# A change to a kernel

A Trainium2 kernel in raw Bass. Each change is traced through the code before it is run; then its result is given, and at the end why.

## The inputs

From the reference program:

~~~python
kernel_name = 'mk_macaron_d1_jaxref_r8_122c66'
~~~

The reference program's inputs, by name, type and shape:

~~~text
L0_attn_x: float32 [4, 512, 512]
L0_attn_Wq: float32 [512, 4096]
L0_attn_Wk: float32 [512, 1024]
L0_attn_Wv: float32 [512, 1024]
L0_attn_Wo: float32 [4096, 512]
L0_attn_bo: float32 [512]
L0_ffn_Wq: float32 [64, 512]
L0_ffn_Wr: float32 [48, 64]
L0_ffn_aux_keys: float32 [128, 64]
L0_ffn_aux_values: float32 [128, 512]
L0_ffn_Wvd: float32 [32, 512]
L0_ffn_Wvu: float32 [512, 32]
L0_ffn_Wu1: float32 [128, 512]
L0_ffn_bu1: float32 [128]
L0_ffn_Wu2: float32 [1, 128]
L0_ffn_bu2: float32 [1]
L0_ffn_gate_w1: float32 []
L0_ffn_gate_bias: float32 []
L0_ffn_log_rel: float32 [128]
~~~

## The kernel

This version passes the check below. Parts that the changes do not touch are left out, as marked.

~~~python
from contextlib import ExitStack
import concourse.bass as bass
from concourse import mybir
ALU = mybir.AluOpType
ACT = mybir.ActivationFunctionType
F32 = mybir.dt.float32
BF16 = mybir.dt.bfloat16
F16 = mybir.dt.float16
AX_X = mybir.AxisListType.X
P = 128
B, T, C = 4, 512, 512
NT = B * T // P
TB = T // P
CC = C // P
G, HG, D = 8, 4, 128
SCALE = float(D) ** -0.5
BOT, RDIM, NSLOT, VB = 64, 48, 128, 32
# ... lines 18 to 21 left out
SELECTED = -3e38
NROPE = 4
BYACT = range(6, 11)
# ... lines 25 to 40 left out
PE_A = {6: [("QRY", 0, 0)], 7: [("SCR", 0, 0)], 9: [("SCR", 0, 1)], 10: [("HID", 0, 0)], 12: [("HOUT", 0, 0), ("ET", 0, 0)],
        18: [("AUX", 0, 0), ("AUX", 0, 1)], 20: [("AUX", 0, 2), ("AUX", 0, 3)]}
PE_B = {15: [("QRY", 1, 0)], 16: [("SCR", 1, 0)], 22: [("SCR", 1, 1)], 28: [("HID", 1, 0)], 30: [("ET", 1, 0), ("HOUT", 1, 0)]}
# ... lines 44 to 83 left out
HEAD = ([("LT", 0, 0, i) for i in range(4)] + [("QRY", 0, 0, 0), ("SCR", 0, 0, 0), ("SCR", 0, 0, 1), ("HID", 0, 0, 0), ("HOUT", 0, 0, 0),
        ("ET", 0, 0, 0), ("MEAN", 0, 0, 0)] + [("AUX", 0, 0, i) for i in range(4)] + [("LT", 1, 0, i) for i in range(4)])
FIRST = [("V", 0, 0, 0), ("K", 0, 0, 0), ("Q", 0, 0, 0), ("Q", 0, 1, 0)]
LAST = [("O", NU - 2, 2, 0), ("O", NU - 2, 3, 0)] + [("O", NU - 1, i, 0) for i in range(4)]
APART = (1, B - 1, 3)
# ... lines 89 to 97 stand in the diff
        n, h = divmod(s, HG)
        out = out + queries_of(n, h) + side(PE_A, PE_B, s) + rest_of(n, h)
    return out + LAST
RING = ring()
BANK = {t: i % 4 for i, t in enumerate(RING)}
BEFORE = {t: RING[i - 4] if i >= 4 else None for i, t in enumerate(RING)}
holds = {BANK[t]: t for t in RING[-4:]}
for t_, k_ in TAIL:
    BANK[t_] = k_
# ... lines 107 to 113 stand in the diff
          3: [(2, "Q0"), (0, "W1"), (0, "W2")]}
HEAD_ITEMS = ([(0, k) for k in ("K", "Q0", "V", "Q1", "Q2", "Q3", "W0", "W1", "W2", "W3")]
              + [(1, k) for k in PIECES])
STAGED = [(1, k) for k in PIECES]
# ... lines 118 to 136 left out
def macaron_kernel(nc: bass.Bass, x, wqkv, wo, bo, cosq, sinq, cosk, sink,
# ... lines 138 to 140 left out
    with ctx:
        def sb(name, shape, dt):
            return ctx.enter_context(nc.sbuf_tensor(name, shape, dt))
# ... lines 144 to 147 left out
        X = sb("X", [P, NT, C], F32)
        XT = sb("XT", [P, 2, 2 * CC, T], F16)
# ... lines 150 to 171 left out
        ones = sb("ones", [P, P], F32)
        bob = sb("bob", [P, C], F32)
        st = sb("st", [P, 3, NT, 6], F32)
        mv = sb("mv", [P, 3, NT, 2], F32)
        rstd, nw = (sb(n, [P, 3, NT], F32) for n in ("rstd", "nw"))
        lvar = sb("lvar", [P, 3, NT], F32)
        z1, z2, zm = sb("z1", [P, TB], F32), sb("z2", [P, TB], F32), sb("zm", [P, TB], F32)
        s1, s2, dm = sb("s1", [P, 2, NT], F32), sb("s2", [P, 2, NT], F32), sb("dm", [P, 2, NT], F32)
        xa, xb = sb("xa", [P, 3, NT], F32), sb("xb", [P, 3, NT], F32)
        hb = sb("hb", [P, 2, C], F32)
        hl = sb("hl", [P, 2 * C], F16)
        fwq = oTf[:, 0:C]
        fvalT = oTf[:, C:2 * C].rearrange("p (c n) -> p c n", c=CC)
        fwvuT = oTf[0:VB, 2 * C:3 * C]
        fwu1T = oTf[:, 3 * C:4 * C].rearrange("p (c n) -> p c n", c=CC)
# ... lines 187 to 192 stand in the diff
        lrb = sb("lrb", [P, NSLOT], F32)
        rk = sb("rk", [RDIM, NSLOT], F32)
        u1T = sb("u1T", [VB, NSLOT], F32)
        wq2 = sb("wq2", [P, CC, 2 * BOT], F16)
        bh, bl = sb("bh", [P, 2 * NSLOT], BF16), sb("bl", [P, 2 * NSLOT], F16)
        qfh, qfl = sb("qfh", [P, T], F16), sb("qfl", [P, T], F16)
# ... lines 199 to 201 left out
        lv, nv = sb("lv", [P, 2, NT], F32), sb("nv", [P, 2, NT], F32)
        lsum, lmean = sb("lsum", [P, 2], F32), sb("lmean", [P, 2], F32)
        gl, gv = sb("gl", [P, 2, NT], F32), sb("gv", [P, 2, NT], F32)
        gt, gt2, gt3 = (sb(n, [P, NT], F32) for n in ("gt", "gt2", "gt3"))
        rsc = sb("rsc", [P, TB, NSLOT], F32)
        mr = sb("mr", [P, TB, NSLOT], F32)
        asc = sb("asc", [P, 2, TB, NSLOT], F32)
        m8 = sb("m8", [P, TB, 8], F32)
        mnr, sm, gs = sb("mnr", [P, 2, NT], F32), sb("sm", [P, 2, NT], F32), sb("gs", [P, 2, NT], F32)
        e0h, e0l = sb("e0h", [P, T], BF16), sb("e0l", [P, T], F16)
        rawf = raw[:, :, :].rearrange("p r n -> p (r n)")
        XF = rawf[:, 0:2 * C * CC // 2].bitcast(F16).rearrange("p (m t) -> p m t", m=2 * CC)
# ... lines 214 to 216 left out
        SC = pb("SC", [P, 3, T], F32)
        PV = pb("PV", [P, T], F32)
        SCf = SC[:, :, :].rearrange("p b n -> p (b n)")
        ld_x = {n: sem(f"ld_x{n}") for n in (0, 2, 4, 8, 12)}
        ld_fr, ld_fq, ld_fu, ld_fv, ld_fs = sem("ld_fr"), sem("ld_fq"), sem("ld_fu"), sem("ld_fv"), sem("ld_fs")
# ... lines 222 to 228 left out
        fs_pe, fs_act, fs_dve, fu_lo = sem("fs_pe"), sem("fs_act"), sem("fs_dve"), sem("fu_lo")
# ... lines 230 to 234 left out
        (q_ps, q_hi, q_lo, u_ps, u_g, u_l, u_d, g_lv, g_ln, g_sum, g_ps, g_mean, r_sc, r_use, r_mn, r_e, r_t, r_hi, r_lo,
         r_aux, r_gs, r_xd) = (
            [sem(f"{n}{f}") for f in range(2)]
            for n in ("q_ps", "q_hi", "q_lo", "u_ps", "u_g", "u_l", "u_d", "g_lv", "g_ln", "g_sum", "g_ps", "g_mean", "r_sc", "r_use",
                      "r_mn", "r_e", "r_t", "r_hi", "r_lo", "r_aux", "r_gs", "r_xd"))
# ... lines 240 to 254 left out
        def bank(task):
            k = BANK[task]
            if k < 4:
                return PJ[:, k, :]
            return SC[:, k - 4, :] if k < 7 else PV[:, :]
        def score_bank(f, bb, i):
            if f == 0 and bb == 0 and i % 2:
                return SC[:, 1 + i // 2, 0:2 * NSLOT]
            if (f, bb, i) == APART:
                return bank(("SCT", f, bb, i))[:, 0:2 * NSLOT]
# ... lines 265 to 270 stand in the diff
            if apart(f, bb):
                return bank(("QRY", f, bb, 0))[:, 0:2 * P]
            return bank(("QRY", f, bb, 0))
        def query_columns(f, bb, j):
            return slice(2 * P * j, 2 * P * (j + 1)) if apart(f, bb) else slice(0, T)
        def query_tiles(f, bb, j):
            return 4 * bb + (2 * j + 2 if apart(f, bb) else 4)
# ... lines 278 to 284 stand in the diff
            return n - len([m for m in odd if m < n])
        def consumed(task):
            kind, a, bb, i = task
            if kind in ("Q", "K"):
# ... lines 289 to 293 left out
            if kind == "LT":
                return ln_lo[a], (0 if a < 2 else 4 * bb) + i + 1
            if kind == "QRY":
                return q_lo[a], 4 * bb + (2 if apart(a, bb) else 4)
# ... lines 298 to 306 stand in the diff
                return u_d[a], bb + 1
            if kind == "ET":
                return r_lo[a], 4 * bb + 4
            if kind == "MEAN":
# ... lines 311 to 317 left out
        def weight_slot(kind, n):
            if kind[0] == "W":
                return wosp[:, n % 2, int(kind[1]), :, :]
            return wsp[:, PIECES.index(kind), :, :]
        def made_slot(kind, n):
            if (n, kind) not in STAGED:
                return weight_slot(kind, n)
            k = PIECES.index(kind)
# ... lines 326 to 331 left out
        def kept_at(kind, n):
            return kept[n % G, KINDS.index(kind), :, :, :]
        def raw_source(kind, n):
            if kind[0] == "W":
                return wo[n % G, :, int(kind[1]), :]
            return wqkv[n % G, :, PIECES.index(kind), :, :].rearrange("p c d -> p (c d)")
# ... lines 338 to 347 left out
        def xt_of(k, bb):
            both = XF if k == 2 else XT[:, bb % 2, :, :]
            return both[:, 0:CC, :], both[:, CC:2 * CC, :]
# ... lines 351 to 356 left out
        def halves_of(k, i):
            if i % 2:
                return hl[:, :]
            return asc[:, 0 if k < 2 else 1, :, :].rearrange("p t n -> p (t n)").bitcast(F16)
        turns = {"hl": [], 0: [], 1: []}
        hb_users = ([], [])
        for s_ in range(NS):
            for _, k_, b_, i_ in side(SP_A, SP_B, s_):
                turns[staging(k_, i_)].append((k_, b_, i_))
                hb_users[i_ % 2].append((k_, b_, i_))
        def landed(k, bb, i):
            where = staging(k, i)
            return ln_x[where], 16 * (turns[where].index((k, bb, i)) + 1)
# ... lines 370 to 377 left out
        def _(sp):
# ... lines 379 to 385 left out
            for dst, src in ((fwrT[:, :], f_wrT), (fkeyT[:, :], f_keyT), (fwr[:, :], f_wr)):
                sp.dma_start(dst, src).then_inc(ld_fr, 16)
# ... lines 388 to 390 left out
            for dst, src in ((fvalT, f_valT.rearrange("(c p) n -> p c n", p=P)),
                             (fwvdT[:, :, :], f_wvdT.rearrange("(c p) n -> p c n", p=P)), (fwvuT, f_wvuT)):
                sp.dma_start(dst, src).then_inc(ld_fv, 16)
# ... lines 394 to 416 left out
            def turn_normal(k, bb, i):
                both = XF if k == 2 else XT[:, bb % 2, :, :]
# ... lines 419 to 430 left out
                sp.dma_start_transpose(both[:, :, lo_slice(i)], halves_of(k, i)).then_inc(ln_x[staging(k, i)], 16)
# ... lines 432 to 435 left out
            for dst, src in ((ck[:, :], cosk), (sk[:, :], sink), (cq[:, :], cosq), (sq[:, :], sinq),
                             (bob[:, :], bo.to_broadcast([P, C]))):
                sp.dma_start(dst, src).then_inc(ld_t, 16)
# ... lines 439 to 464 left out
        def _(pool):
# ... lines 466 to 468 left out
            nc.gpsimd.memset(ones[:, :], 1.0).then_inc(cst0, 1)
# ... lines 470 to 484 left out
            def normal_lo(k, bb, i):
                both = halves_of(k, i)
# ... lines 487 to 515 left out
            def out_lo(s):
# ... lines 517 to 528 left out
                for c in parts(1):
                    ins = nc.gpsimd.tensor_tensor(oTl[:, n % 2, h, c], of[:, s % 2, c], oTh[:, n % 2, h, c], ALU.subtract)
                ins.then_inc(o_lo, 1)
            pool.wait_ge(ld_fu, 16)
            pool.wait_ge(fs_act, prepared("act", "wu1"))
            nc.gpsimd.tensor_tensor(ul[:, :, :], fwu1T, uh[:, :, :], ALU.subtract).then_inc(fu_lo, 1)
            pool.wait_ge(x_ab[0], 1)
            pool.wait_ge(r_mn[0], 2)
            for n in range(4):
                nc.gpsimd.tensor_scalar(X[:, n, :], X[:, n, :], xa[:, 0, n:n + 1], xb[:, 0, n:n + 1], ALU.mult,
                                        ALU.add).then_inc(x_up[0], 1)
            pool.wait_ge(r_mn[0], 4)
# ... lines 541 to 555 left out
            for s in range(NS):
# ... lines 557 to 559 left out
                for _, m, idx, _ in queries_of(n, h):
# ... lines 561 to 566 left out
                for kind, m, _, _ in rest_of(n, h):
# ... lines 568 to 572 left out
                    weight_low(ITEM[it])
            def aux_add(n):
                pool.wait_ge(x_up[2], n + 1)
                pool.wait_ge(r_xa[1], n // 2 + 1)
# ... lines 577 to 582 stand in the diff
        def _(act):
            roots, totals = [0], [0]
            for n in (0, 2):
                act.dma_start(X[:, n:n + 2, :], x_v[:, n:n + 2, :]).then_inc(ld_x[n], 16)
            for dst, src in ((lrb[:, :], f_lr.to_broadcast([P, NSLOT])), (bu1[:, :], f_bu1), (wu2T[:, :], f_wu2T),
                             (bu2[:, :], f_bu2.to_broadcast([P, 1])), (gw[:, :], f_gw.to_broadcast([P, 1])),
                             (gb[:, :], f_gb.to_broadcast([P, 1]))):
                act.dma_start(dst, src).then_inc(ld_fs, 16)
            LOGS = "natural_log_exp_and_others"
            def root(k, call, c0, c1):
# ... lines 593 to 597 left out
                nc.scalar.activation(rstd[:, k, c], lvar[:, k, c], ACT.Exp, scale=-0.5).then_inc(ln_sd[k], 1)
            def turned_hi(k, bb, i):
                hi, _ = xt_of(k, bb)
# ... lines 601 to 607 left out
                nc.scalar.copy(hi[:, :, lo_slice(i)], bank(("LT", k, bb, i)).rearrange("p (c t) -> p c t", c=CC)
                               ).then_inc(ln_hi[k], 1)
            def normal_hi(k, bb, i):
                f = 0 if k < 2 else 1
                act.wait_ge(ln_h[k], 4 * bb + i + 1)
                if i == 0:
                    used = bb + 1 if k == 1 else bb
                    if used:
                        act.wait_ge(r_t[f], 4 * used)
                where = staging(k, i)
                j = turns[where].index((k, bb, i))
# ... lines 619 to 621 left out
            def base(k, bb, i):
# ... lines 623 to 625 left out
                nc.scalar.activation(X[:, n, :], X[:, n, :], ACT.Identity, bias=xb[:, k, n:n + 1],
                                     scale=xa[:, k, n:n + 1]).then_inc(x_up[k], 1)
            def query_hi(f, bb, j=0):
                act.wait_ge(q_ps[f], query_tiles(f, bb, j))
                k = QUERIES.index((f, bb))
                if k and j == 0:
                    f_, b_ = QUERIES[k - 1]
                    act.wait_ge(r_sc[f_], 4 * b_ + 4)
                c = query_columns(f, bb, j)
                nc.scalar.copy(qfh[:, c], query_bank(f, bb, j)).then_inc(q_hi[f], 2 if apart(f, bb) else 4)
            def gelu(f, bb, loaded=False):
# ... lines 637 to 642 left out
                nc.scalar.activation(gT[:, :], bank(("HID", f, bb, 0)), ACT.Gelu_apprx_tanh,
# ... lines 644 to 648 left out
            def exps_ffn(f, bb, tiles=range(TB)):
                act.wait_ge(r_mn[f], 4 * bb + tiles[-1] + 1)
                for i in tiles:
                    n = 4 * bb + i
                    nc.scalar.activation(asc[:, f, i, :], asc[:, f, i, :], ACT.Exp, bias=mnr[:, f, n:n + 1],
                                         scale=-1.0, accum_out=sm[:, f, n:n + 1]).then_inc(r_e[f], 1)
            def e_hi(f, bb, tiles=range(TB)):
                act.wait_ge(r_t[f], 4 * bb + tiles[-1] + 1)
                if f == 0 and bb:
                    act.wait_ge(r_aux[0], 4 * bb)
                c = slice(tiles[0] * P, (tiles[-1] + 1) * P)
                nc.scalar.copy(e_of(f, bb)[0][:, c], bank(("ET", f, bb, 0))[:, c]).then_inc(r_hi[f], len(tiles))
            def gate_exp(j, c0, c1):
                act.wait_ge(g_ex, j + 1)
                nc.scalar.activation(gt2[:, c0:c1], gt[:, c0:c1], ACT.Exp, scale=-1.0).then_inc(g_exd, 1)
# ... lines 664 to 675 left out
            def value_hi(n):
                act.wait_ge(s_v, n + 1)
                nc.scalar.copy(vh[:, n % 2, :, :],
                               bank(("V", n, 0, 0)).rearrange("p (a d) -> p a d", a=TB)).then_inc(v_hi, 1)
# ... lines 680 to 689 left out
            def exps(s):
                par = s % 2
                for k, tiles in enumerate(SBANKS):
                    act.wait_ge(d_min, 3 * s + k + 1)
                    for i in tiles:
                        pt = p[:, par, SOFF[i]:SOFF[i] + (i + 1) * P]
                        ins = nc.scalar.activation(pt, pt, ACT.Exp, bias=mn[:, par, i:i + 1], scale=-1.0,
                                                   accum_out=rs[:, par, i:i + 1])
                    ins.then_inc(a_exp, 1)
            def p_hi(s):
# ... lines 700 to 703 left out
                for i in range(TB):
                    w = (i + 1) * P
                    nc.scalar.activation(phl[:, par, high(i, 0):high(i, i) + 1:3, :],
                                         p[:, par, SOFF[i]:SOFF[i] + w].rearrange("p (k t) -> p k t", t=P), ACT.Copy,
                                         scale=ri[:, par, i:i + 1]).then_inc(a_ph, 1)
            def total(n, func, sums_):
# ... lines 710 to 713 left out
                nc.scalar.activation(t2[:, j % NROPE, :], X[:, n, :], func, bias=X[:, n, 0:1], scale=-1.0,
# ... lines 715 to 725 left out
            act.wait_ge(fs_pe, prepared("pe", "rk"))
            nc.scalar.copy(rk[:, :], SC[0:RDIM, 0, 0:NSLOT]).then_inc(fs_act, 1)
            act.wait_ge(ld_fq, 16)
            nc.scalar.activation(t1[:, 0, :], fwq, ACT.Abs, accum_out=fql[:, 0:1]).then_inc(fs_act, 1)
            turned_hi(0, 0, 0)
            act.wait_ge(fs_dve, prepared("dve", "wq scales"))
            nc.scalar.activation(t1[0:BOT, 1, :], fwq[0:BOT, :], ACT.Copy, scale=fqr[0:BOT, 0:1]).then_inc(fs_act, 1)
            turned_hi(0, 0, 1)
            act.wait_ge(fs_pe, prepared("pe", "wqT"))
            nc.scalar.copy(wq2[:, :, 0:BOT], SC[:, 2, 0:CC * BOT].rearrange("p (c d) -> p c d", c=CC)).then_inc(fs_act, 1)
# ... lines 736 to 743 stand in the diff
            query_hi(0, 0, 1)
            sums(BYACT[0])
            sums(BYACT[1])
            act.wait_ge(ld_fs, 96)
            gelu(0, 0)
            exps_ffn(0, 0, (0, 1))
            act.wait_ge(fs_pe, prepared("pe", "v2"))
            nc.scalar.copy(v2h[:, :], PV[:, :]).then_inc(fs_act, 1)
# ... lines 752 to 765 left out
            root(0, 1, 4, NT)
# ... lines 767 to 775 left out
            for s in range(NS):
# ... lines 777 to 781 left out
                for _, m, idx, _ in queries_of(n, h):
# ... lines 783 to 800 left out
                for kind, m, _, _ in rest_of(n, h):
# ... lines 802 to 807 left out
            def tail_sigmoid(j, c0, c1):
                c = slice(c0, c1)
                act.wait_ge(g_ex, j + 1)
                nc.scalar.activation(gt2[:, c], gt[:, c], ACT.Exp, scale=-1.0).then_inc(g_act, 1)
# ... lines 812 to 814 left out
                nc.scalar.activation(gt2[:, c], gt2[:, c], ACT.Exp, scale=-1.0).then_inc(g_exd, 1)
# ... lines 816 to 818 left out
            bb = B - 1
            def squares(i):
                n = 4 * bb + i
                act.wait_ge(o_add, 4 * (NU - 1) + i + 1)
# ... lines 823 to 829 stand in the diff
                nc.scalar.activation(t1[:, n // 2 % NROPE, :], bank(("AUX", 1, n // 4, n % 4)), ACT.Copy,
                                     scale=gs[:, 1, n:n + 1]).then_inc(r_xa[1], 1)
            for i in range(3):
                squares(i)
# ... lines 834 to 846 left out
            gelu(1, bb, True)
            tail_sigmoid(9, 0, 12)
            exps_ffn(1, bb, (0, 1))
            exps_ffn(1, bb, (2,))
# ... lines 851 to 861 stand in the diff
        def _(dve):
            chain = [0]
            def link(ins):
                chain[0] += 1
# ... lines 866 to 869 left out
            def variance(k, c0, c1):
                tiles = [n for n in range(c0, c1) if k or n not in BYACT]
                dve.wait_ge(ln_m[k], c1 - 4 if k == 1 else (c1 - len(BYACT) if k == 0 and c1 == NT else c1))
                for n in tiles:
                    ins = nc.vector.bn_aggr(mv[:, k, n, :], st[:, k, n, :])
                ins.then_inc(ln_v[k], 1)
            def deviation(k, call, c0, c1):
# ... lines 877 to 879 left out
                link(nc.vector.tensor_tensor(nw[:, k, c], rstd[:, k, c], rstd[:, k, c], ALU.mult))
                link(nc.vector.scalar_tensor_tensor(out=nw[:, k, c], in0=var, scalar=EPS, in1=nw[:, k, c],
                                                    op0=ALU.add, op1=ALU.mult))
                link(nc.vector.tensor_scalar(nw[:, k, c], nw[:, k, c], -0.5, 1.5, ALU.mult, ALU.add))
                link(nc.vector.tensor_tensor(rstd[:, k, c], rstd[:, k, c], nw[:, k, c], ALU.mult))
            def base_factors(k, c0, c1):
                c = slice(c0, c1)
                nc.vector.tensor_scalar(xa[:, k, c], rstd[:, k, c], 0.5, 1.0, ALU.mult, ALU.add)
                nc.vector.scalar_tensor_tensor(out=xb[:, k, c], in0=mv[:, k, c, 0], scalar=-0.5,
                                               in1=rstd[:, k, c], op0=ALU.mult, op1=ALU.mult).then_inc(x_ab[k], 1)
            def normal(k, bb, i):
# ... lines 891 to 894 left out
                elif not by_pe(k, bb):
                    users = hb_users[i % 2]
                    j = users.index((k, bb, i))
# ... lines 898 to 900 left out
                nc.vector.tensor_scalar(normal_of(k, bb, i), X[:, n, :], mv[:, k, n, 0:1], rstd[:, k, n:n + 1],
                                        ALU.subtract, ALU.mult).then_inc(ln_h[k], 1)
            def turned_lo(k, bb, i):
                hi, lo = xt_of(k, bb)
                dve.wait_ge(ln_hi[k], (0 if k < 2 else 4 * bb) + i + 1)
                nc.vector.tensor_tensor(lo[:, :, lo_slice(i)],
                                        bank(("LT", k, bb, i)).rearrange("p (c t) -> p c t", c=CC),
# ... lines 908 to 946 stand in the diff
                dve.wait_ge(u_l[f], bb + 1)
                nc.vector.tensor_scalar(gl[:, f, 4 * bb:4 * bb + 4], bank(("HOUT", f, bb, 0))[:, 0:TB], bu2[:, 0:1],
                                        None, ALU.add).then_inc(u_d[f], 1)
            def e_lo(f, bb, tiles=range(TB)):
                eh, el = e_of(f, bb)
                dve.wait_ge(r_hi[f], 4 * bb + tiles[-1] + 1)
                c = slice(tiles[0] * P, (tiles[-1] + 1) * P)
                nc.vector.tensor_tensor(el[:, c], bank(("ET", f, bb, 0))[:, c], eh[:, c], ALU.subtract
                                        ).then_inc(r_lo[f], len(tiles))
            def variance_logs(f):
# ... lines 957 to 959 left out
                nc.vector.tensor_tensor(gv[:, f, :], mv[:, k, :, 1], nv[:, f, :], ALU.mult).then_inc(g_lv[f], 1)
# ... lines 961 to 963 left out
            def log_mean(f):
                dve.wait_ge(g_ps[f], 1)
                w = TAU_HIGH - TAU_LOW
                nc.vector.tensor_scalar(lmean[:, f:f + 1], bank(("MEAN", f, 0, 0))[:, 0:1], 2 * w / (B * T), 2 * w * 1e-6,
                                        ALU.mult, ALU.add).then_inc(g_mean[f], 1)
                dve.wait_ge(g_mean[f], 1)
                link(nc.vector.reciprocal(lmean[:, f:f + 1], lmean[:, f:f + 1]))
                link(nc.vector.tensor_scalar(nv[:, f, :], lv[:, f, :], lmean[:, f:f + 1], -TAU_LOW / w, ALU.mult, ALU.add))
# ... lines 972 to 979 left out
            def gate_2(f, c0, c1):
                c = slice(c0, c1)
                link(nc.vector.scalar_tensor_tensor(out=gt3[:, c], in0=gt2[:, c], scalar=2.5 / (TAU_HIGH - TAU_LOW),
                                                    in1=nv[:, f, c], op0=ALU.mult, op1=ALU.add))
                link(nc.vector.tensor_scalar(gt3[:, c], gt3[:, c], 0.0, 1.0, ALU.max, ALU.min))
                link(nc.vector.tensor_scalar(gt[:, c], gt3[:, c], gw[:, 0:1], gb[:, 0:1], ALU.mult, ALU.add))
                nc.vector.tensor_scalar_max(gt[:, c], gt[:, c], -40.0).then_inc(g_ex, 1)
            def gate_3(c0, c1):
                c = slice(c0, c1)
                link(nc.vector.scalar_tensor_tensor(out=gt3[:, c], in0=gt2[:, c], scalar=EARLY_EXIT, in1=gt2[:, c],
                                                    op0=ALU.is_ge, op1=ALU.mult))
# ... lines 991 to 993 left out
            def scales(f, c0, c1):
                c = slice(c0, c1)
                nc.vector.scalar_tensor_tensor(out=gs[:, f, c], in0=sm[:, f, c], scalar=0.5, in1=gt3[:, c],
# ... lines 997 to 1003 stand in the diff
                                               in1=X[:, n, :], op0=ALU.mult, op1=ALU.add).then_inc(r_xd[f], 1)
            def rope(kind, n, idx):
                r = rope_index(kind, n, idx)
# ... lines 1007 to 1014 left out
                q = bank((kind, n, idx, 0))
                nc.vector.tensor_tensor(t1[:, j, :], q, c_[:, :], ALU.mult)
                nc.vector.tensor_tensor(t2[0:H, j, :], q[H:P, :], s_[0:H, :], ALU.mult)
                nc.vector.tensor_tensor(t2[H:P, j, :], q[0:H, :], s_[H:P, :], ALU.mult).then_inc(rope_mul, 1)
            def weight_low(r):
# ... lines 1020 to 1024 left out
                nc.vector.tensor_tensor(w[:, 1, :], raw[:, r % NRAW, :], w[:, 0, :].bitcast(BF16), ALU.subtract
                                        ).then_inc(w_lo, 1)
            def rope_total(r):
                dve.wait_ge(rope_mul, r + 1)
                nc.vector.tensor_tensor(t1[:, r, :], t1[:, r, :], t2[:, r, :], ALU.add).then_inc(rope_sum, 1)
            def rope_low(r, hi, lo):
                dve.wait_ge(rope_hi, r + 1)
                nc.vector.tensor_tensor(lo, t1[:, r, :], hi, ALU.subtract).then_inc(rope_lo, 1)
            def value_lo(n):
                dve.wait_ge(v_hi, n + 1)
                nc.vector.tensor_tensor(vl[:, n % 2, :, :], bank(("V", n, 0, 0)).rearrange("p (a d) -> p a d", a=TB),
                                        vh[:, n % 2, :, :], ALU.subtract).then_inc(v_lo, 1)
            def project_add(n, i):
# ... lines 1038 to 1043 left out
                nc.vector.tensor_tensor(X[:, t, :], bank(("O", n, i, 0)), X[:, t, :], ALU.add).then_inc(o_add, 1)
# ... lines 1045 to 1047 left out
            def minima(s):
# ... lines 1049 to 1051 left out
                for k, tiles in enumerate(SBANKS):
                    dve.wait_ge(s_sc, 3 * s + k + 1)
                    for i in tiles:
                        w = (i + 1) * P
                        ins = nc.vector.tensor_tensor_reduce(
                            out=p[:, par, SOFF[i]:SOFF[i] + w], in0=SCf[:, SOFF[i]:SOFF[i] + w],
                            in1=maskw[:, T - w:T], scale=1.0, scalar=3e38, op0=ALU.add, op1=ALU.min,
                            accum_out=mn[:, par, i:i + 1])
                    ins.then_inc(d_min, 1)
            def p_lo(s, i):
# ... lines 1062 to 1064 left out
                nc.vector.scalar_tensor_tensor(
                    out=phl[:, par, low(i, 0):low(i, i) + 1, :], in0=p[:, par, SOFF[i]:SOFF[i] + w].rearrange("p (k t) -> p k t", t=P),
                    scalar=ri[:, par, i:i + 1], in1=phl[:, par, high(i, 0):high(i, i) + 1:3, :], op0=ALU.mult,
                    op1=ALU.subtract).then_inc(d_pl, 1)
# ... lines 1069 to 1072 left out
            def moments_of_sums():
                c = slice(BYACT[0], BYACT[-1] + 1)
                dve.wait_ge(a_tot, 2 * len(BYACT))
                link(nc.vector.tensor_scalar(s1[:, 0, c], s1[:, 0, c], 1.0 / C, None, ALU.mult))
                nc.vector.tensor_tensor(mv[:, 0, c, 0], X[:, c, 0], s1[:, 0, c], ALU.subtract)
                link(nc.vector.tensor_tensor(dm[:, 0, c], s1[:, 0, c], s1[:, 0, c], ALU.mult))
                nc.vector.scalar_tensor_tensor(out=mv[:, 0, c, 1], in0=s2[:, 0, c], scalar=1.0 / C, in1=dm[:, 0, c],
                                               op0=ALU.mult, op1=ALU.subtract).then_inc(ln_v[0], 1)
            def aux_first(i):
                dve.wait_ge(r_aux[0], i + 1)
                dve.wait_ge(x_up[0], i + 1)
                dve.wait_ge(r_gs[0], 1)
                nc.vector.scalar_tensor_tensor(out=X[:, i, :], in0=bank(("AUX", 0, 0, i)), scalar=gs[:, 0, i:i + 1],
                                               in1=X[:, i, :], op0=ALU.mult, op1=ALU.add,
                                               accum_out=s1[:, 1, i:i + 1]).then_inc(r_xd[0], 1)
            def variance_of_squares():
                c = slice(0, 4)
                dve.wait_ge(r_xd[0], 4)
                link(nc.vector.tensor_scalar(mv[:, 1, c, 0], s1[:, 1, c], 1.0 / C, None, ALU.mult))
                link(nc.vector.tensor_tensor(dm[:, 1, c], X[:, c, 0], mv[:, 1, c, 0], ALU.subtract))
                link(nc.vector.tensor_tensor(dm[:, 1, c], dm[:, 1, c], dm[:, 1, c], ALU.mult))
                dve.wait_ge(a_tot, 2 * len(BYACT) + 4)
                nc.vector.scalar_tensor_tensor(out=mv[:, 1, c, 1], in0=s2[:, 1, c], scalar=1.0 / C, in1=dm[:, 1, c],
                                               op0=ALU.mult, op1=ALU.subtract).then_inc(ln_v[1], 1)
            def query_factors():
# ... lines 1098 to 1103 stand in the diff
                                        wq2[:, :, 0:BOT], ALU.subtract).then_inc(fs_dve, 1)
            def score_weights_lo():
# ... lines 1106 to 1112 stand in the diff
            variance(0, 0, 4)
            deviation(0, 0, 0, 4)
            normal(0, 0, 0)
            normal(0, 0, 1)
# ... lines 1117 to 1123 left out
            turned_lo(0, 0, 3)
            score_weights_lo()
            query_lo(0, 0, 0)
            query_lo(0, 0, 1)
# ... lines 1128 to 1134 stand in the diff
            arrived(4)
            arrived(5)
            dve.wait_ge(fs_pe, prepared("pe", "u1T"))
            nc.vector.tensor_copy(u1T[:, :], SC[0:VB, 0, 0:NSLOT]).then_inc(fs_dve, 1)
# ... lines 1139 to 1145 left out
            for n in range(13, NT):
                moments(0, n)
            variance(0, 4, NT)
# ... lines 1149 to 1153 left out
            dve.wait_ge(fs_act, prepared("act", "v2"))
            nc.vector.tensor_tensor(v2l[:, :], PV[:, :], v2h[:, :], ALU.subtract).then_inc(fs_dve, 1)
# ... lines 1156 to 1161 left out
            scales(0, 0, 4)
            for i in range(4):
                aux_first(i)
            variance_of_squares()
# ... lines 1166 to 1170 left out
            deviation(0, 1, 4, NT)
            base_factors(0, 4, NT)
# ... lines 1173 to 1186 left out
            for s in range(NS):
# ... lines 1188 to 1202 left out
                for stage, k, bb, i in side(DVE_A, DVE_B, s):
# ... lines 1204 to 1213 left out
                    if stage == "scr":
                        take_scores(k, bb, (2 * i, 2 * i + 1))
# ... lines 1216 to 1226 left out
                    if stage == "g3":
# ... lines 1228 to 1230 left out
                        scales(0, 4 * bb, 4 * bb + 4)
# ... lines 1232 to 1236 left out
                for kind, m, idx, _ in rest_of(n, h):
# ... lines 1238 to 1245 left out
            for _, n, i, _ in LAST[:2]:
                project_add(n, i)
            bb = B - 1
            def project_last(i):
# ... lines 1250 to 1252 left out
                nc.vector.scalar_tensor_tensor(out=X[:, t, :], in0=bank(("O", n, i, 0)), scalar=1.0, in1=X[:, t, :],
                                               op0=ALU.mult, op1=ALU.add, accum_out=z1[:, i:i + 1]).then_inc(o_add, 1)
            def variance_of_squares(i0, i1):
                i, c = slice(i0, i1), slice(4 * bb + i0, 4 * bb + i1)
                dve.wait_ge(o_add, 4 * (NU - 1) + i1)
                link(nc.vector.tensor_scalar(mv[:, 2, c, 0], z1[:, i], 1.0 / C, None, ALU.mult))
                link(nc.vector.tensor_tensor(zm[:, i], X[:, c, 0], mv[:, 2, c, 0], ALU.subtract))
                link(nc.vector.tensor_tensor(zm[:, i], zm[:, i], zm[:, i], ALU.mult))
                dve.wait_ge(a_z, i1)
                nc.vector.scalar_tensor_tensor(out=mv[:, 2, c, 1], in0=z2[:, i], scalar=1.0 / C, in1=zm[:, i],
                                               op0=ALU.mult, op1=ALU.subtract).then_inc(ln_v[2], 1)
            gate_1(1, 0, 12, 3)
            inverse_sums(1, 0, 12, 3)
            project_last(0)
            project_last(1)
            project_last(2)
            variance_of_squares(0, 2)
# ... lines 1270 to 1277 stand in the diff
            base_factors(2, 12, NT)
            turned_lo(2, bb, 0)
            turned_lo(2, bb, 1)
            turned_lo(2, bb, 2)
            turned_lo(2, bb, 3)
            variance_logs(1)
            query_lo(1, bb, 0)
# ... lines 1285 to 1291 stand in the diff
            log_mean(1)
            select(0, 1)
            dve.wait_ge(g_exd, 9)
            gate_2(1, 0, 12)
            select(2)
            dve.wait_ge(g_exd, 10)
# ... lines 1298 to 1318 stand in the diff
            mm = nc.tensor.matmul
            def mm3(out_, lh, ll, rh, rl, start, stop):
                mm(out_, lh, rh, start=start, stop=False)
                mm(out_, lh, rl, start=False, stop=False)
                return mm(out_, ll, rh, start=False, stop=stop)
# ... lines 1324 to 1331 left out
            def turn_tile(k, bb, i):
                free(("LT", k, bb, i))
                pe.wait_ge(ln_h[k], 4 * bb + i + 1)
                src, dst = normal_of(k, bb, i), bank(("LT", k, bb, i))
                for c in range(CC):
                    ins = nc.tensor.transpose(dst[:, lo_slice(c)], src[:, lo_slice(c)], ident[:, :])
                ins.then_inc(ln_t[k], 1)
            def query(f, bb, j=0):
                free(("QRT" if j else "QRY", f, bb, j))
                hi, lo = xt_of(2 * f, bb)
                for t in range(2 * j, 2 * j + 2) if apart(f, bb) else range(TB):
                    turned(2 * f, bb, t)
                cols = query_columns(f, bb, j)
                for c in range(CC):
                    mm(query_bank(f, bb, j), wq2[:, c, :], hi[:, c, cols], start=c == 0, stop=False)
                    ins = mm(query_bank(f, bb, j), wq2[:, c, :], lo[:, c, cols], start=False, stop=c == CC - 1)
                ins.then_inc(q_ps[f], 2 if apart(f, bb) else 4)
            def score_tiles(f, bb, j):
                free(("SCR", f, bb, j))
                pe.wait_ge(q_lo[f], query_tiles(f, bb, j))
                for t in range(2):
# ... lines 1353 to 1360 stand in the diff
                for i in range(TB):
                    turned(2 * f, bb, i)
                for c in range(CC):
                    ins = mm3(bank(("HID", f, bb, 0)), uh[:, c, :], ul[:, c, :], hi[:, c, :], lo[:, c, :],
                              c == 0, c == CC - 1)
                ins.then_inc(u_ps[f], 1)
            def hidden_out(f, bb):
                free(("HOUT", f, bb, 0))
                pe.wait_ge(u_g[f], bb + 1)
                for i in range(TB):
                    ins = mm(bank(("HOUT", f, bb, 0))[:, i:i + 1], gT[:, lo_slice(i)], wu2T[:, :], start=True, stop=True)
                ins.then_inc(u_l[f], 1)
            def mean(f):
                free(("MEAN", f, 0, 0))
                pe.wait_ge(g_sum[f], 1)
                mm(bank(("MEAN", f, 0, 0))[:, 0:1], ones[:, :], lsum[:, f:f + 1], start=True, stop=True).then_inc(g_ps[f], 1)
            def turn_e(f, bb):
                free(("ET", f, bb, 0))
                for i in range(TB):
                    pe.wait_ge(r_e[f], 4 * bb + i + 1)
                    nc.tensor.transpose(bank(("ET", f, bb, 0))[:, lo_slice(i)], asc[:, f, i, :], ident[:, :]
                                        ).then_inc(r_t[f], 1)
            def auxiliary(f, bb, i):
                free(("AUX", f, bb, i))
                eh, el = e_of(f, bb)
                pe.wait_ge(r_lo[f], 4 * bb + i + 1)
                mm3(bank(("AUX", f, bb, i)), eh[:, lo_slice(i)], el[:, lo_slice(i)], v2h[:, :], v2l[:, :],
                    True, True).then_inc(r_aux[f], 1)
            def ffn_task(task):
# ... lines 1390 to 1394 left out
                if kind == "SCR":
# ... lines 1396 to 1402 left out
                if kind == "ET":
                    turn_e(k, bb)
                if kind == "AUX":
# ... lines 1406 to 1414 left out
            def project_out(n, idx, heads):
                ts = lo_slice(idx)
                for h in heads:
                    wh, wl = halves(f"W{h}", n)
                    ins = mm3(bank(("O", n, idx, 0)), oTh[:, n % 2, h, ts], oTl[:, n % 2, h, ts], wh, wl,
                              h == 0, h == HG - 1)
                return ins
            def project_values(n, tiles):
# ... lines 1423 to 1477 left out
            def scores(s):
                n, h = divmod(s, HG)
                pe.wait_ge(rope_lo, rope_index("Q", n, h) + 1)
                for k, tiles in enumerate(SBANKS):
                    if s > 0:
                        pe.wait_ge(d_min, 3 * s + k - 2)
                    for i in tiles:
                        w = (i + 1) * P
                        ts = lo_slice(i)
# ... lines 1487 to 1493 left out
            mm(SC[0:RDIM, 0, 0:NSLOT], fwrT[:, :], fkeyT[0:BOT, :], start=True, stop=True).then_inc(fs_pe, 1)
            pe.wait_ge(fs_act, prepared("act", "rk"))
            mm(SC[:, 1, 0:NSLOT], fwr[:, :], rk[:, :], start=True, stop=True).then_inc(fs_pe, 1)
# ... lines 1497 to 1499 left out
            pe.wait_ge(fs_act, prepared("act", "wq rows"))
# ... lines 1501 to 1505 left out
            pe.wait_ge(fs_dve, prepared("dve", "wq"))
            query(0, 0, 0)
            query(0, 0, 1)
            pe.wait_ge(fs_dve, prepared("dve", "b1"))
# ... lines 1510 to 1517 left out
            pe.wait_ge(ld_fs, 96)
            ffn_task(("HOUT", 0, 0, 0))
            pe.wait_ge(fs_dve, prepared("dve", "u1T"))
            mm(PV[:, :], u1T[:, :], fwvuT, start=True, stop=True).then_inc(fs_pe, 1)
            ffn_task(("ET", 0, 0, 0))
            ffn_task(("MEAN", 0, 0, 0))
            pe.wait_ge(fs_dve, prepared("dve", "v2"))
# ... lines 1525 to 1564 left out
def kernel(**inputs):
# ... lines 1566 to 1570 left out
    wq = a["L0_attn_Wq"].reshape(CC, P, G, HG, D)[..., perm].transpose(2, 1, 3, 0, 4)
# ... lines 1572 to 1600 left out
~~~

## The check

Each version is built for the chip and then run in the instruction-level simulator with its race detector on. The run must end, and the outputs must be finite and agree with the reference within bounds. A version can fail by a data race, a semaphore race, a deadlock, NaN or inf, wrong values, a read of memory that it has not written, or a refusal by the build. The simulator fills memory that was never written with NaN and refuses most reads of bytes that still belong to an earlier tile. The race detector takes semaphore waits and drains, with what follows from them, as order. Queue order serves between TensorE's matmuls and transposes, except in the row-tile case below; on another engine it does not order a compute instruction's write after an earlier compute instruction's read, whatever the distance. It also counts as data races, when nothing orders them, two engines on one PSUM bank and 32-partition quadrant, reads included; two matmuls from different row tiles of one tiling mode into one bank and quadrant; and two Pool instructions in which different Q7 cores both read or both write the same 16 partitions, the cores being counted from each operand's start partition. A wait on an engine's compute instruction covers its earlier compute instructions. Most reads of SBUF or PSUM bytes last written under another tensor's name are refused, padding included.

## Change 1, to the kernel above

~~~diff
--- before.py
+++ after.py
@@ -89,9 +89,9 @@
 TAIL = ([(("AUX", 1, 0, i), 4 + i) for i in range(4)] + [(("LT", 2, 3, i), i) for i in range(4)]
         + [(("QRY", 1, 3, 0), 0), (("QRT", 1, 3, 1), 1), (("SCR", 1, 3, 0), 2), (("MEAN", 1, 0, 0), 0), (("SCR", 1, 3, 1), 3),
            (("SCT",) + APART, 1), (("HID", 1, 3, 0), 0), (("HOUT", 1, 3, 0), 2)]
-        + [(("AUX", 1, 1, n - 4), n) for n in (4, 5, 6)] + [(("ET", 1, 3, 0), 1)]
-        + [(("AUX", 1, n // 4, n % 4), k) for n, k in ((7, 7), (8, 3), (9, 0), (10, 2), (11, 4), (12, 5), (13, 6), (14, 7),
-                                                       (15, 3))])
+        + [(("AUX", 1, n // 4, n % 4), k) for n, k in ((5, 5), (7, 7), (4, 4))] + [(("ET", 1, 3, 0), 1)]
+        + [(("AUX", 1, n // 4, n % 4), k) for n, k in ((6, 6), (8, 0), (9, 3), (11, 5), (10, 2), (12, 4), (13, 7), (14, 6),
+                                                       (15, 0))])
 def ring():
     out = HEAD + FIRST
     for s in range(NS):
@@ -107,7 +107,7 @@
     BEFORE[t_] = holds.get(k_, ("ATT", NS - 1, 0, 0))
     holds[k_] = t_
 PREPARED = {"pe": ["rk", "rmat", "wqT", "u1T", "v2"], "act": ["rk", "wq sums", "wq rows", "wq", "b0", "b1", "wu1", "v2"],
-            "dve": ["wq scales", "wq", "b0", "b1", "u1T", "v2"]}
+            "dve": ["wq scales", "b scales", "lr2", "wq", "b0", "b1", "u1T", "v2"]}
 def prepared(engine, what):
     return PREPARED[engine].index(what) + 1
 REFILL = {0: [(1, "Q1"), (-1, "W3")], 1: [(1, "Q2"), (1, "V")], 2: [(1, "Q3"), (2, "K"), (0, "W0")],
@@ -187,6 +187,8 @@
         fwr, fwrT = sb("fwr", [RDIM, 2 * BOT], F32), sb("fwrT", [BOT, RDIM], F32)
         fkeyT = sb("fkeyT", [2 * BOT, NSLOT], F32)
         fql, fqs, fqr = (sb(n, [P, 1], F32) for n in ("fql", "fqs", "fqr"))
+        fqb = sb("fqb", [P, 2], F32)
+        lr2 = sb("lr2", [1, 2 * NSLOT], F32)
         fwvdT = sb("fwvdT", [P, CC, VB], F32)
         bu1, wu2T = sb("bu1", [P, 1], F32), sb("wu2T", [P, 1], F32)
         bu2, gw, gb = sb("bu2", [P, 1], F32), sb("gw", [P, 1], F32), sb("gb", [P, 1], F32)
@@ -265,6 +267,8 @@
             return bank(("SCR", f, bb, i // 2))[:, 2 * NSLOT * (i % 2):2 * NSLOT * (i % 2 + 1)]
         def apart(f, bb):
             return (f, bb) in ((0, 0), (1, B - 1))
+        def taken(f, bb):
+            return 4 * (bb - 1 if f == 0 else bb)
         def query_bank(f, bb, j):
             if j and apart(f, bb):
                 return PV[:, 0:2 * P] if f == 0 else bank(("QRT", f, bb, 1))[:, 0:2 * P]
@@ -278,7 +282,10 @@
         QUERIES = [(0, 0), (0, 1), (0, 2), (1, 0), (0, 3), (1, 1), (1, 2), (1, 3)]
         def rope_index(kind, n, idx):
             return 5 * n if kind == "K" else 5 * n + idx + 1
-        odd = [1, 3, 5]
+        odd = [1, 3, 5, 7, 9, 11]
+        PRODUCTS = [4 * t[2] + t[3] for t, _ in TAIL if t[0] == "AUX"]
+        def product(f, n):
+            return PRODUCTS.index(n) + 1 if f else n + 1
         def odd_tile(f, n):
             return f == 1 and n in odd
         def evens(n):
@@ -298,9 +305,11 @@
             if kind == "QRT":
                 return q_lo[a], 4 * bb + 4
             if kind == "SCR":
-                return r_use[a], 4 * bb + 2 * i + 2
+                if apart(a, bb):
+                    return r_mn[a], 4 * bb + min(2 * i + 2, APART[2] if (a, bb) == APART[0:2] else 4)
+                return r_use[a], taken(a, bb) + 2 * i + 2
             if kind == "SCT":
-                return r_use[a], 4 * bb + i + 1
+                return r_mn[a], 4 * bb + i + 1
             if kind == "HID":
                 return u_g[a], bb + 1
             if kind == "HOUT":
@@ -577,6 +586,7 @@
                 nc.gpsimd.tensor_tensor(X[:, n, :], X[:, n, :], t1[:, n // 2 % NROPE, :], ALU.add).then_inc(r_xp[1], 1)
             out_lo(NS - 2)
             out_lo(NS - 1)
+            pool.wait_ge(r_mn[1], NT)
             for n in odd:
                 aux_add(n)
         @block.scalar
@@ -736,8 +746,9 @@
             turned_hi(0, 0, 2)
             turned_hi(0, 0, 3)
             act.wait_ge(fs_pe, prepared("pe", "rmat"))
-            nc.scalar.activation(bh[:, 0:NSLOT], SC[:, 1, 0:NSLOT], ACT.Copy, scale=fqs[:, 0:1]).then_inc(fs_act, 1)
-            nc.scalar.activation(bh[:, NSLOT:2 * NSLOT], fkeyT[:, :], ACT.Copy, scale=fqs[:, 0:1]).then_inc(fs_act, 1)
+            act.wait_ge(fs_dve, prepared("dve", "b scales"))
+            nc.scalar.activation(bh[:, 0:NSLOT], SC[:, 1, 0:NSLOT], ACT.Copy, scale=fqb[:, 0:1]).then_inc(fs_act, 1)
+            nc.scalar.activation(bh[:, NSLOT:2 * NSLOT], fkeyT[:, :], ACT.Copy, scale=fqb[:, 1:2]).then_inc(fs_act, 1)
             act.wait_ge(ld_fu, 16)
             nc.scalar.copy(uh[:, :, :], fwu1T).then_inc(fs_act, 1)
             query_hi(0, 0, 0)
@@ -823,7 +834,7 @@
                 nc.scalar.activation(t2[:, i, :], X[:, n, :], ACT.Square, bias=X[:, n, 0:1], scale=-1.0,
                                      accum_out=z2[:, i:i + 1]).then_inc(a_z, 1)
             def aux_odd(n):
-                act.wait_ge(r_aux[1], n + 1)
+                act.wait_ge(r_aux[1], product(1, n))
                 act.wait_ge(r_gs[1], 1 if n < 12 else 2)
                 if n // 2 >= NROPE:
                     act.wait_ge(r_xp[1], n // 2 - NROPE + 1)
@@ -851,11 +862,14 @@
             aux_odd(1)
             aux_odd(3)
             exps_ffn(1, bb, (3,))
+            aux_odd(5)
             tail_sigmoid(10, 12, NT)
             e_hi(1, bb)
-            aux_odd(5)
+            aux_odd(7)
             tail_sigmoid(11, 12, NT)
             base(2, bb, 3)
+            aux_odd(9)
+            aux_odd(11)
             act.wait_ge(r_xd[1], evens(15))
             act.dma_start(out_v[:, 14:15, :], X[:, 14:15, :]).then_inc(st_out, 16)
         @block.vector
@@ -908,39 +922,43 @@
                                         hi[:, :, lo_slice(i)], ALU.subtract).then_inc(ln_lo[k], 1)
             def take_scores(f, bb, tiles):
                 i0, i1 = tiles[0], tiles[-1] + 1
-                if len(tiles) == 2:
-                    both = bank(("SCR", f, bb, i0 // 2)).rearrange("p (t n) -> p t n", t=2)
-                else:
-                    both = score_bank(f, bb, i0).unsqueeze(1)
+                both = bank(("SCR", f, bb, i0 // 2)).rearrange("p (t n) -> p t n", t=2)
                 lr = lrb[:, :].unsqueeze(1).to_broadcast([P, i1 - i0, NSLOT])
                 ts = slice(i0, i1)
                 dve.wait_ge(r_sc[f], 4 * bb + i1)
                 if i0 == 0 and bb:
                     dve.wait_ge(r_t[f], 4 * bb)
-                nc.vector.scalar_tensor_tensor(out=rsc[:, ts, :], in0=both[:, :, 0:NSLOT], scalar=RDIM ** -0.5, in1=lr,
-                                               op0=ALU.mult, op1=ALU.add)
-                nc.vector.scalar_tensor_tensor(out=asc[:, f, ts, :], in0=both[:, :, NSLOT:2 * NSLOT],
-                                               scalar=-BOT ** -0.5, in1=lr, op0=ALU.mult,
-                                               op1=ALU.subtract).then_inc(r_use[f], i1 - i0)
+                nc.vector.tensor_tensor(rsc[:, ts, :], both[:, :, 0:NSLOT], lr, ALU.add)
+                nc.vector.tensor_tensor(asc[:, f, ts, :], both[:, :, NSLOT:2 * NSLOT], lr, ALU.subtract
+                                        ).then_inc(r_use[f], i1 - i0)
             def query_lo(f, bb, j=0):
                 dve.wait_ge(q_hi[f], query_tiles(f, bb, j))
                 c = query_columns(f, bb, j)
                 nc.vector.tensor_tensor(qfl[:, c], query_bank(f, bb, j), qfh[:, c], ALU.subtract
                                         ).then_inc(q_lo[f], 2 if apart(f, bb) else 4)
             def top(f, bb, tiles):
-                dve.wait_ge(r_use[f], 4 * bb + tiles[-1] + 1)
+                if apart(f, bb):
+                    dve.wait_ge(r_sc[f], 4 * bb + tiles[-1] + 1)
+                    if bb:
+                        dve.wait_ge(r_t[f], 4 * bb)
+                    route = {i: score_bank(f, bb, i)[:, 0:NSLOT] for i in tiles}
+                    attn = {i: score_bank(f, bb, i)[:, NSLOT:2 * NSLOT] for i in tiles}
+                else:
+                    dve.wait_ge(r_use[f], taken(f, bb) + tiles[-1] + 1)
+                    route = {i: rsc[:, i, :] for i in tiles}
+                    attn = {i: asc[:, f, i, :] for i in tiles}
                 for i in tiles:
-                    ins = nc.vector.max(m8[:, i, :], rsc[:, i, :])
+                    ins = nc.vector.max(m8[:, i, :], route[i])
                 link(ins)
                 for i in tiles:
-                    ins = nc.vector.match_replace(mr[:, i, :], m8[:, i, :], rsc[:, i, :], SELECTED)
+                    ins = nc.vector.match_replace(mr[:, i, :], m8[:, i, :], route[i], SELECTED)
                 link(ins)
                 ts = slice(tiles[0], tiles[-1] + 1)
                 link(nc.vector.tensor_scalar(mr[:, ts, :], mr[:, ts, :], 0.99 * SELECTED, MASKED, ALU.is_gt, ALU.mult))
                 for i in tiles:
                     n = 4 * bb + i
                     ins = nc.vector.tensor_tensor_reduce(
-                        out=asc[:, f, i, :], in0=asc[:, f, i, :], in1=mr[:, i, :], scale=1.0, scalar=3e38,
+                        out=asc[:, f, i, :], in0=attn[i], in1=mr[:, i, :], scale=1.0, scalar=3e38,
                         op0=ALU.add, op1=ALU.min, accum_out=mnr[:, f, n:n + 1])
                 ins.then_inc(r_mn[f], len(tiles))
             def learned(f, bb):
@@ -997,7 +1015,7 @@
                                                op0=ALU.mult, op1=ALU.mult).then_inc(r_gs[f], 1)
             def aux_add(f, bb, i, gates):
                 n = 4 * bb + i
-                dve.wait_ge(r_aux[f], n + 1)
+                dve.wait_ge(r_aux[f], product(f, n))
                 dve.wait_ge(x_up[2 * f], n + 1)
                 dve.wait_ge(r_gs[f], gates)
                 nc.vector.scalar_tensor_tensor(out=X[:, n, :], in0=bank(("AUX", f, bb, i)), scalar=gs[:, f, n:n + 1],
@@ -1098,6 +1116,11 @@
                 dve.wait_ge(fs_act, prepared("act", "wq sums"))
                 link(nc.vector.tensor_scalar(fqs[:, :], fql[:, :], 1.0 / 256, 1e-30, ALU.mult, ALU.max))
                 nc.vector.reciprocal(fqr[:, :], fqs[:, :]).then_inc(fs_dve, 1)
+                nc.vector.tensor_scalar(fqb[:, 0:1], fqs[:, :], RDIM ** -0.5, None, ALU.mult)
+                nc.vector.tensor_scalar(fqb[:, 1:2], fqs[:, :], -BOT ** -0.5, None, ALU.mult).then_inc(fs_dve, 1)
+                dve.wait_ge(ld_fs, 96)
+                nc.vector.tensor_copy(lr2[0:1, 0:NSLOT], lrb[0:1, :])
+                nc.vector.tensor_scalar(lr2[0:1, NSLOT:2 * NSLOT], lrb[0:1, :], -1.0, None, ALU.mult).then_inc(fs_dve, 1)
             def query_weights_lo():
                 dve.wait_ge(fs_act, prepared("act", "wq"))
                 nc.vector.tensor_tensor(wq2[:, :, BOT:2 * BOT], SC[:, 2, 0:CC * BOT].rearrange("p (c d) -> p c d", c=CC),
@@ -1106,7 +1129,7 @@
                 for k, whole in enumerate((SC[:, 1, 0:NSLOT], fkeyT[:, :])):
                     c = slice(k * NSLOT, (k + 1) * NSLOT)
                     dve.wait_ge(fs_act, prepared("act", f"b{k}"))
-                    nc.vector.scalar_tensor_tensor(out=bl[:, c], in0=whole, scalar=fqs[:, 0:1], in1=bh[:, c], op0=ALU.mult,
+                    nc.vector.scalar_tensor_tensor(out=bl[:, c], in0=whole, scalar=fqb[:, k:k + 1], in1=bh[:, c], op0=ALU.mult,
                                                    op1=ALU.subtract).then_inc(fs_dve, 1)
             for n in range(4):
                 arrived(n)
@@ -1128,7 +1151,6 @@
             base_factors(0, 0, 4)
             dve.wait_ge(ld_fs, 96)
             def select_first(i):
-                take_scores(0, 0, (i,))
                 top(0, 0, (i,))
             select_first(0)
             select_first(1)
@@ -1270,8 +1292,8 @@
             project_last(3)
             deviation(2, bb, 12, 14)
             normal(2, bb, 0)
+            variance_of_squares(2, 4)
             normal(2, bb, 1)
-            variance_of_squares(2, 4)
             deviation(2, bb + 1, 14, 16)
             normal(2, bb, 2)
             normal(2, bb, 3)
@@ -1285,7 +1307,6 @@
             query_lo(1, bb, 1)
             log_sum(1)
             def select(*tiles):
-                take_scores(1, bb, tiles)
                 top(1, bb, tiles)
             def add(n):
                 aux_add(1, n // 4, n % 4, 1 if n < 12 else 2)
@@ -1298,21 +1319,22 @@
             gate_3(0, 12)
             scales(1, 0, 12)
             select(3)
-            add(0)
-            add(2)
             learned(1, bb)
             gate_1(1, 12, NT, 4)
             inverse_sums(1, 12, NT, 4)
-            add(4)
-            add(6)
+            add(0)
+            add(2)
             dve.wait_ge(g_exd, 11)
             gate_2(1, 12, NT)
             e_lo(1, bb)
-            add(7)
+            add(4)
+            add(6)
             dve.wait_ge(g_exd, 12)
             gate_3(12, NT)
             scales(1, 12, NT)
-            for n in range(8, NT):
+            add(8)
+            add(10)
+            for n in range(12, NT):
                 add(n)
         @block.tensor
         def _(pe):
@@ -1353,8 +1375,10 @@
                     if (f, bb, 2 * j + t) == APART:
                         free(("SCT", f, bb, 2 * j + t))
                     ts = lo_slice(2 * j + t)
-                    mm3(score_bank(f, bb, 2 * j + t), qfh[:, ts], qfl[:, ts], bh[:, :], bl[:, :], True, True
-                        ).then_inc(r_sc[f], 1)
+                    dst = score_bank(f, bb, 2 * j + t)
+                    if apart(f, bb):
+                        mm(dst, ones[0:1, :], lr2[:, :], start=True, stop=False)
+                    mm3(dst, qfh[:, ts], qfl[:, ts], bh[:, :], bl[:, :], not apart(f, bb), True).then_inc(r_sc[f], 1)
             def hidden(f, bb):
                 free(("HID", f, bb, 0))
                 hi, lo = xt_of(2 * f, bb)
~~~

### Trace

1. The hunks in order.
- TAIL: new order and banks for AUX(1,·).
- PREPARED: two DVE entries added.
- Allocation: `fqb` [P,2] and `lr2` [1,256].
- `taken` added. `odd` now has six tiles. `PRODUCTS`/`product` added.
- `consumed`: SCR and SCT of apart blocks now use `r_mn`.
- Pool: waits `r_mn[1]` at NT before the odd adds.
- ACT: `bh` uses `fqb`; `aux_odd` uses `product`; new call order.
- DVE: `take_scores` becomes two `tensor_tensor`; `top` reads PSUM for apart blocks; `query_factors` fills `fqb` and `lr2`; `bl` uses `fqb`; `variance_of_squares(2, 4)` moves up; the tail adds are reordered.
- PE: a K=1 matmul seeds the apart score banks.

2. Does the `fs_dve` count match PREPARED? The increments run: reciprocal 1, second `fqb` write 2, second `lr2` write 3, then wq 4, b0 5, b1 6. The list has the same order, and every printed wait goes through `prepared`. ACT waits for 2 before reading `fqb`. The first `fqb` column is covered by the later increment, and `fqs` was written through `link`. The DVE wait `ld_fs` 96 needs six ACT DMAs, which ACT issues at its start. It closes.

3. Who writes the seed operands before PE reads them? `score_tiles(0,0,·)` comes after `pe.wait_ge(fs_dve, prepared("dve", "b1"))`, which is 6, past `lr2` at 3. `lr2[0:1, ...]` covers 0:128 and 128:256, the whole tensor. `ones` is a Pool memset with `cst0`; PE's wait on it stands in left-out lines. It is needed there for constants such as `ident`, used by the early transposes, but the exact line is not printed.

4. Is the accumulation sound? The sequence is start=True with K=1, N=256, then three matmuls with start=False. In PSUM the first clears the bank bits and sets its 256 columns, and the rest add. Block (1,3) places tiles 0 and 1 in bank 2 at columns 0:256 and 256:512. Tile 1's start clears bits for the whole bank, as the Trainium skill's PSUM page states, but tile 0's group is already complete and its data stays. PE matmuls complete in program order. The K=1 operands start at partition 0, and the others use the full array, so no two different row tiles of one mode arise. It closes.

5. Is the arithmetic equal? Before: route = s·48^-0.5 + lr, attention = −s·64^-0.5 − lr. Now `bh` and `bl` carry fqs·48^-0.5 in columns 0:128 and −fqs·64^-0.5 in 128:256. The seed is [lr, −lr] for apart blocks; elsewhere DVE does +lr and −lr. Both match. `bl` is f16 of a smaller residual, so a little precision is lost near the subnormals, with a slight risk for top-8 ties. `fqb[:, k:k + 1]` is the same factor on ACT and DVE.

6. Is `top` legal on PSUM? `max`, `match_replace` and `tensor_tensor_reduce` each take one tensor from PSUM; `m8` and `mr` are SBUF. That satisfies the one-PSUM-input rule. Is the bank shared with a PE write meanwhile? For (0,0) tile 0 is in the SCR0 bank, 1 in SC1, 2 in the SCR1 bank, 3 in SC2: all separate, so single-tile reads do not meet the next tile. For (1,3) `select(0,1)` waits `r_sc` 14, both tiles of bank 2. Tile 2 is in bank 3 and tile 3 in bank 1. No conflict.

7. `consumed`: SCR(0,0,0) gives `r_mn` 2, SCR(0,0,1) 4. SCR(1,3,0) gives 14, SCR(1,3,1) min(4,3)=3, so 15, and SCT 16. Each is at or after the last PSUM read, since the reduce increments last. SC1 and SC2 are next written by `scores(0)`, which waits `rope_lo`, a DVE increment after the selects.

8. `r_use` without the apart blocks: f=0, bb=1 starts at 0 and `taken` gives 0; bb=3 gives 8. f=1, bb=0..2 gives 0, 4, 8. `take_scores` increments by two. The counts agree. The old `r_t` wait at 4·bb for `asc` is kept inside `top`.

9. Product order: PRODUCTS = 0,1,2,3,5,7,4,6,8,9,11,10,12,13,14,15. `product(1,5)`=5, `product(1,4)`=7, `product(1,10)`=12. PE's tail loop is left out; these counts hold when it follows TAIL.

10. Does the tail deadlock? AUX5 (bank 5) follows AUX1, freed by `aux_odd(1)`; AUX7 follows AUX3, freed by `aux_odd(3)`. Both stand ahead of `exps_ffn(1, bb, (3,))` and need `r_gs` 1, made before `select(3)`. AUX4 follows AUX0, freed by `add(0)`, which follows `learned` (HOUT, earlier on PE) and `inverse_sums` (`r_e` 16, from ACT exps). ET in bank 1 follows SCT, `r_mn` 16. AUX6 needs `add(2)`. `e_lo` needs `e_hi`, which needs ET, which of DVE's adds needs only `add(0)`: satisfied before it. ACT's `aux_odd(5)` before `tail_sigmoid(10)` needs AUX5 only. There is no cycle.

11. The rest of the tail: AUX8 takes bank 0 after HID, AUX9 bank 3 after SCR1, AUX11 bank 5 after `aux_odd(5)`, AUX10 bank 2 after HOUT, AUX12 bank 4 after `add(4)`, AUX13 bank 7 after `aux_odd(7)`, AUX14 bank 6 after `add(6)`, AUX15 bank 0 after `add(8)`. DVE issues 4, 6, 8, 10 before 12 to 15. ACT does 7 before 9 and 11. No cycle here.

12. Odd tiles: `aux_odd(9)` reuses `t1` slot 0 and waits `r_xp` 1; 11 reuses slot 1 and waits 2. Pool adds 1,3,5,7,9,11 with `r_xa` thresholds 1 to 6, matching ACT's order. Pool's new `r_mn` 16 wait depends on `select(3)`, which needs nothing from these adds. DVE's even sequence 0,2,4,6,8,10,12..15 matches `evens`; `evens(15)`=9 is tile 14. The stores for 7, 9 and 11 are in left-out SP lines.

13. `variance_of_squares(2, 4)` before `normal(2, bb, 1)` needs `o_add` from `project_last(3)`, already issued, and `a_z` 4 from ACT's `squares(3)`. Could ACT need normal 1 first? That line is left out; nothing printed shows it. `ln_v[2]` increments keep their order.

14. Weighing: no printed line fails. The riskiest new access is the DVE read of seeded score banks in PSUM, closed by `r_sc` before and `r_mn` before reuse. Remaining risk lies in the left-out tail orders and in top-8 precision. The forecast is a pass.

Verdict before the run: it passes the check (chance of passing: 79 in 100).

### Result

The version passed the check. It also gave the right result on a Trainium2 chip.

## Why change 1 passed

A near version failed with a data race:

~~~text
PsumBankConflict: PSUM bank conflict (core 0): DVE READ(SC) and the earlier PE WRITE(SC) both use PSUM bank 6, partitions 0-31, and nothing orders them: the earlier instruction is PE instruction #8547 and engine DVE is only synchronized with PE instructions through #8544.
Prior Instruction I-21768 :  PE Matmult out=[dt.float32@SC_set+1024:[[1536, 128], [1, 512]]] in=[dt.bfloat16@v2h_set:[[512, 128], [1, 512]], dt.float16@raw_set+6912:[[8192, 128], [1, 128]]] start_tensor_calc=False stop_tensor_calc=True tile_size=(128, 128) tile_position=(0, 0)  update:S[r_aux1]++1
[cut]
~~~

From that version to this one:

~~~diff
--- before.py
+++ after.py
@@ -284,4 +284,7 @@
             return 5 * n if kind == "K" else 5 * n + idx + 1
         odd = [1, 3, 5, 7, 9, 11]
+        PRODUCTS = [4 * t[2] + t[3] for t, _ in TAIL if t[0] == "AUX"]
+        def product(f, n):
+            return PRODUCTS.index(n) + 1 if f else n + 1
         def odd_tile(f, n):
             return f == 1 and n in odd
@@ -832,5 +835,5 @@
                                      accum_out=z2[:, i:i + 1]).then_inc(a_z, 1)
             def aux_odd(n):
-                act.wait_ge(r_aux[1], n + 1)
+                act.wait_ge(r_aux[1], product(1, n))
                 act.wait_ge(r_gs[1], 1 if n < 12 else 2)
                 if n // 2 >= NROPE:
@@ -1013,5 +1016,5 @@
             def aux_add(f, bb, i, gates):
                 n = 4 * bb + i
-                dve.wait_ge(r_aux[f], n + 1)
+                dve.wait_ge(r_aux[f], product(f, n))
                 dve.wait_ge(x_up[2 * f], n + 1)
                 dve.wait_ge(r_gs[f], gates)
~~~

Products of f = 1 are issued out of tile order, so `n + 1` no longer counts them. From TAIL, `PRODUCTS` is 0, 1, 2, 3, 5, 7, 4, 6, 8, 9, 11, 10, 12, 13, 14, 15, and `dve.wait_ge(r_aux[f], product(f, n))` asks for each tile's own place.

The near version waited with `n + 1`. For tile 6 that is 7, while AUX6 is the eighth product: `r_aux[1]` can stand at 7 before it. TAIL puts AUX6 in bank 6, which is `SC[:, 2, :]`. The message names that bank, a DVE read, and PE #8547, whose `v2h_set` operand and `update:S[r_aux1]++1` mark the last matmul of a product, likely AUX6. DVE was ordered only through #8544. That is likely the last ET transpose, reached through `r_t`, `e_hi` and `e_lo`, since one product takes three matmuls.

The same count gives tile 10 a wait of 11 against a needed 12 (not run alone). Tile 4 would wait 5 against 7, but `e_lo` stands before `add(4)` and already follows ET, which TAIL puts after AUX4.

The deciding rule comes from the check's text and the PSUM page: two engines on one bank and quadrant must be ordered. The page adds that the chip raises an error and can return wrong data.

The trace in hindsight. The forecast was right. Step 9 decided it: its order and `product(1,5)`=5, `product(1,4)`=7, `product(1,10)`=12 recount correctly, though it did not say that tiles 4, 6 and 10 would wait too little under `n + 1`. Steps 3, 9, 12 and 13 rested partly on left-out lines: PE's wait for `ones`, PE's tail loop, the SP stores, and ACT's place for `squares(3)`. Step 10 also took the `r_e` 16 wait of `inverse_sums` from a left-out body. The passing run settles these doubts for the simulator, together with the precision doubt of step 5; the chip run gave the right result.

To carry over. When a change reorders the products that one counting semaphore reports, recompute every consumer's threshold from the issue order, and compare it with the tile index: a threshold that is too low lets a PSUM read meet the write where nothing else orders the two.
